# A change to a kernel

A Trainium2 kernel in raw Bass. Each change is traced through the code before it is run; then its result is given, and at the end why.

## The inputs

From the reference program:

~~~python
kernel_name = 'mk_gnn_preln_d2_gnn_r16_6123b6'
~~~

The reference program's inputs, by name, type and shape:

~~~text
x: float32 [3125, 256]
src: int32 [100000]
dst: int32 [100000]
edge_weight: float32 [100000]
L0_gnn_W1: float32 [256, 256]
L0_gnn_b1: float32 [256]
L0_gnn_g1: float32 [256]
L0_gnn_be1: float32 [256]
L0_gnn_W2: float32 [256, 256]
L0_gnn_b2: float32 [256]
L0_gnn_g2: float32 [256]
L0_gnn_be2: float32 [256]
L0_gnn_Wp: float32 [256, 256]
L0_gnn_bp: float32 [256]
L1_gnn_W1: float32 [256, 512]
L1_gnn_attn_l1: float32 [8, 64]
L1_gnn_attn_r1: float32 [8, 64]
L1_gnn_W2: float32 [512, 256]
L1_gnn_attn_l2: float32 [1, 256]
L1_gnn_attn_r2: float32 [1, 256]
~~~

## The kernel

This version passes the check below. Parts that the changes do not touch are left out, as marked.

~~~python
from contextlib import ExitStack
import concourse.bass as bass
from concourse import mybir
F32 = mybir.dt.float32
I32 = mybir.dt.int32
BF16 = mybir.dt.bfloat16
ALU = mybir.AluOpType
ACT = mybir.ActivationFunctionType
AX = mybir.AxisListType.X
P = 128
N = 3125
NB = 25
NP = NB * P
LAST = N - (NB - 1) * P
E = 100000
CH = 256
NC = 391
EP = NC * CH
J = EP // P
EFULL = (P - 1) * J
NS = E // CH + NB
D = 256
BIG = 1.0e30
EPS = 1e-5
class Eng:
    def __init__(self, sem):
        self.sem, self.n, self.q, self.seen = sem, 0, [], {}
    def need(self, *toks):
        for t in toks:
            if t is None:
                continue
            sem, v = t
            if self.seen.get(id(sem), 0) < v:
                self.seen[id(sem)] = v
                self.q.append(lambda e, sem=sem, v=v: e.wait_ge(sem, v))
    def do(self, f, *toks):
        self.need(*toks)
        self.n += 1
        self.q.append(lambda e: f(e).then_inc(self.sem, 1))
        return self.sem, self.n
    def raw(self, f, *toks):
        self.need(*toks)
        self.q.append(f)
    def replay(self, e):
        for f in self.q:
            f(e)
class Landing:
    def __init__(self, sem):
        self.sem, self.n = sem, 0
    def go(self, eng, f, *toks):
        eng.need(*toks)
        self.n += 16
        eng.q.append(lambda e: f(e).then_inc(self.sem, 16))
        return self.sem, self.n
def program(nc, x, src, dst, ew, w1, b1, g1, be1, w2, b2, g2, be2, wp, bp,
            gw1, al1, ar1, gw2, al2, ar2, out):
    ctx = ExitStack()
    with ctx:
        def sb(name, shape, dt=F32):
            return ctx.enter_context(nc.sbuf_tensor(name, shape, dt))
        def psum(name, shape):
            return ctx.enter_context(nc.psum_tensor(name, shape, F32))
        def sem(name):
            return ctx.enter_context(nc.semaphore(name))
        def dram(name, shape, dt=F32):
            return nc.dram_tensor(name, shape, dt).ap()
        V, T, A, G, S = (Eng(sem(f"s_{n}")) for n in "vtags")
        lands = {}
        def land(name):
            if name not in lands:
                lands[name] = Landing(sem(f"l_{name}"))
            return lands[name]
        t0 = dram("t0", [NP, D])
        t1 = dram("t1", [NP, D])
        t2 = dram("t2", [NP, 2 * D])
        t3 = dram("t3", [NP, D])
        el_d = dram("el_d", [NP, 8])
        el2_d = dram("el2_d", [NP, 1])
        h_d = dram("h_d", [EP, 8])
        h2_d = dram("h2_d", [EP, 1])
        ex_d = dram("ex_d", [NC, P, 16])
        ex2_d = dram("ex2_d", [NC, P, 2])
        es_d = dram("es_d", [NC, CH], I32)
        ed_d = dram("ed_d", [NC, CH], I32)
        edp_d = dram("edp_d", [EP + 2], I32)
        ewt_d = dram("ewt_d", [NC, CH])
        a0 = sb("a0", [P, 13000])
        a1 = sb("a1", [P, NB, D])
        xres = sb("xres", [P, NB, D])
        a3 = sb("a3", [P, 6400])
        src_n = sb("src_n", [P, J], I32)
        dst_n = sb("dst_n", [P, J], I32)
        w_n = a3[:, 1000:1000 + J]
        nh = sb("nh", [P, J])
        negh = sb("negh", [P, J])
        negt = sb("negt", [P, J])
        dl = sb("dl", [P, 2, 512])
        ndl = sb("ndl", [P, 2, 512])
        wsl = sb("wsl", [P, 2, 512])
        srci = sb("srci", [P, 2, 512], I32)
        br = sb("br", [4, P], I32)
        cr = sb("cr", [4, P], I32)
        w1s = sb("w1s", [P, 2, D])
        w2s = sb("w2s", [P, 2, D])
# ... lines 105 to 108 left out
        att1 = sb("att1", [P, 2, 512])
        att2 = sb("att2", [P, 2, D])
        iota = sb("iota", [P, P])
        iotab = sb("iotab", [P, P], BF16)
        ident = sb("ident", [P, P])
        ones = sb("ones", [P, P])
        upper = sb("upper", [P, P])
        ioc = sb("ioc", [P, 32])
        sio = sb("sio", [P, 4])
        small = sb("small", [P, 512])
        smalli = sb("smalli", [P, 64], I32)
        ends = sb("ends", [1, 2], I32)
        oh = sb("oh", [P, 4, 2, P])
        oht = sb("oht", [P, 2, P])
        exb = sb("exb", [P, 8, 16])
        yt = sb("yt", [P, 2, 512])
        stat = sb("stat", [P, NB, 6])
        mv = sb("mv", [P, NB, 2])
        rstd = sb("rstd", [P, NB])
        nmr = sb("nmr", [P, NB])
        elr = sb("elr", [P, NB, 16])
        den = sb("den", [P, NB, 8])
        sidx = sb("sidx", [P, NB], I32)
        deg = sb("deg", [P, NB])
        acol = sb("acol", [P, 4])
        ct = sb("ct", [8, 2, P + 1])
        cin = sb("cin", [P, 8])
        big0, big1 = psum("big0", [P, 1024]), psum("big1", [P, 1024])
        pbig = [big0, big1]
        tp = [psum("tp0", [P, 512]), psum("tp1", [P, 512])]
        mp = [psum("mp0", [P, 512]), psum("mp1", [P, 512])]
        def bc(ap, shape):
            return ap.to_broadcast(shape)
        c_i = G.do(lambda e: e.iota(iota[:, :], [[1, P]], base=0, channel_multiplier=0, allow_small_or_imprecise_dtypes=True))
        c_ib = G.do(lambda e: e.iota(iotab[:, :], [[1, P]], base=0, channel_multiplier=0, allow_small_or_imprecise_dtypes=True))
        c_ic = G.do(lambda e: e.iota(ioc[:, :], [[1, 32]], base=0, channel_multiplier=0, allow_small_or_imprecise_dtypes=True))
        c_s = G.do(lambda e: e.iota(sio[:, :], [[P, 4]], base=0, channel_multiplier=1, allow_small_or_imprecise_dtypes=True))
        c_z = G.do(lambda e: e.memset(ident[:, :], 0.0))
        c_id = G.do(lambda e: e.affine_select(out=ident[:, :], in_=ident[:, :], compare_op=ALU.not_equal, fill=1.0, base=0,
                                              pattern=[[-1, P]], channel_multiplier=1), c_z)
        c_on = G.do(lambda e: e.memset(ones[:, :], 1.0))
        c_zu = G.do(lambda e: e.memset(upper[:, :], 0.0))
        c_up = G.do(lambda e: e.affine_select(out=upper[:, :], in_=upper[:, :], compare_op=ALU.is_ge, fill=1.0, base=0,
                                              pattern=[[-1, P]], channel_multiplier=1), c_zu)
        ce = G.do(lambda e: e.memset(ends[:, 0:1], -1))
        ce = G.do(lambda e: e.memset(ends[:, 1:2], 5000), ce)
        m1 = V.do(lambda e: e.memset(dst_n[:, :], 4000))
        m2 = V.do(lambda e: e.memset(src_n[:, :], 0))
        m3 = V.do(lambda e: e.memset(w_n, 0.0))
        m4 = V.do(lambda e: e.memset(xres[:, NB - 1, :], 0.0))
        def nat(t, d, name, dep):
            lt = None
            for lo, p0, pn in ((0, 0, P - 1), (EFULL, P - 1, 1)):
                n = J if pn > 1 else E - EFULL
                lt = land(name).go(S, lambda e, lo=lo, p0=p0, pn=pn, n=n: e.dma_start(
                    t[p0:p0 + pn, 0:n], d[lo:lo + pn * n].rearrange("(p n) -> p n", n=n)), dep)
            return lt
        d_dst = nat(dst_n, dst, "dst", m1)
        half = 12
        d_x = land("x").go(S, lambda e: e.dma_start(xres[:, 0:half, :], x[0:half * P, :].rearrange("(b p) n -> p b n", p=P)))
        d_src = nat(src_n, src, "src", m2)
        d_w = nat(w_n, ew, "w", m3)
        land("x").go(S, lambda e: e.dma_start(xres[:, half:NB - 1, :], x[half * P:(NB - 1) * P, :].rearrange("(b p) n -> p b n", p=P)))
# ... lines 172 to 189 left out
        cnt = small[:, 0:NB]
# ... lines 191 to 213 left out
        for i, (name, d, dep) in enumerate((("rs", es_d, d_es), ("rd", ed_d, d_ed), ("rw", ewt_d, d_ew))):
# ... lines 215 to 231 left out
        for f, dep, tab in ((rsf, v_rs, srci), (rdf, v_rd, dl), (a0[:, 2048:3072], rows["rw"], wsl)):
# ... lines 233 to 242 left out
        for i, (q, tab) in enumerate(((bs, br), (cs, cr))):
            t = T.do(lambda e, q=q, i=i: e.transpose(banks[i][0:4, 0:P], q, ident[:, :]), v_tab)
            v_reg = V.do(lambda e, i=i, tab=tab: e.tensor_copy(tab[:, :], banks[i][0:4, 0:P]), t)
        def stats(b, ap, *deps):
            s = V.do(lambda e: e.bn_stats(stat[:, b, :], ap), *deps)
            return V.do(lambda e: e.bn_aggr(mv[:, b, :], stat[:, b, :]), s)
        def scales(dep):
            s = V.do(lambda e: e.tensor_scalar(nmr[:, :], mv[:, :, 1], EPS, None, ALU.add), dep)
            s = A.do(lambda e: e.activation(rstd[:, :], nmr[:, :], ACT.Sqrt), s)
            s = V.do(lambda e: e.reciprocal(rstd[:, :], rstd[:, :]), s)
            s = V.do(lambda e: e.tensor_tensor(nmr[:, :], mv[:, :, 0], rstd[:, :], ALU.mult), s)
            return V.do(lambda e: e.tensor_scalar(nmr[:, :], nmr[:, :], -1.0, None, ALU.mult), s)
        def norm(b, o, i, func, *deps):
            return A.do(lambda e: e.activation(o, i, func, bias=nmr[:, b:b + 1], scale=rstd[:, b:b + 1]), *deps)
        GRP = 5
        def store(t, name, b, tok):
            if b % GRP == GRP - 1:
                return land(name).go(S, lambda e: e.dma_start(
                    t[(b - GRP + 1) * P:(b + 1) * P, :].rearrange("(b p) n -> p b n", p=P), a1[:, b - GRP + 1:b + 1, :]), tok)
            return None
        for b in range(NB):
            v = stats(b, xres[:, b, :], d_x)
        v = scales(v)
        for b in range(NB):
            a = norm(b, a1[:, b, :], xres[:, b, :], ACT.Relu, v)
            tab_ready = store(t0, "t0", b, a) or None
        NR = 6
        ring_free = [None] * 8
        oh_free = [None] * 4
        ps_free = [None, None]
        ex_free = [None] * 8
        regs = {}
        def block_of(e, s):
            if s % 4 == 0:
                if "b" not in regs:
                    regs["b"] = [e.alloc_register(f"rb{i}") for i in range(4)]
                k = s // P
                e.load(regs["b"], br[k:k + 1, s % P:s % P + 4])
            return e.snap(regs["b"][s % 4], min_val=0, max_val=NB - 1)
        def chunk_of(e, s):
            if s % 4 == 0:
                if "c" not in regs:
                    regs["c"] = [e.alloc_register(f"rc{i}") for i in range(4)]
                k = s // P
                e.load(regs["c"], cr[k:k + 1, s % P:s % P + 4])
            return e.snap(regs["c"][s % 4], min_val=0, max_val=NC - 1)
        def aggregate(name, table, mode, acc, start, side=None):
            F = 512 if mode == "heads" else 256
            W = {"weights": 256, "heads": 520, "one": 257}[mode]
            nr = NR
            exd = {"heads": ex_d, "one": ex2_d}.get(mode)
            ew_ = 16 if mode == "heads" else 2
            pend = None
            done = start
            for s in range(NS):
                r = s % nr
                buf = [a3[:, (2 * r + k) * 512:(2 * r + k) * 512 + F] for k in range(2)]
                if exd is not None:
                    q = s % 8
                    x_in = land(f"ex{q}").go(S, lambda e, s=s, q=q: e.dma_start(
                        exb[:, q, 0:ew_], exd[bass.ds(chunk_of(e, s), 1), :, :].rearrange("o p f -> (o p) f")), ex_free[q], start, v_reg)
                for k in range(2):
                    g_in = land(f"g{r}").go(G, lambda e, s=s, k=k, buf=buf: e.indirect_dma_start(
                        out=buf[k], out_offset=None, in_=table,
                        in_offset=bass.IndirectOffsetOnAxis(ap=srci[:, k, s:s + 1], axis=0)), ring_free[r], start, v_tab)
                so = s % 4
                oks = []
                for k in range(2):
                    o = oh[:, so, k, :]
                    if mode == "heads":
                        a = A.do(lambda e, s=s, k=k: e.activation(oht[:, k, :], iota[:, :], ACT.Abs, bias=ndl[:, k, s:s + 1]),
                                 v_ndl, c_i, oh_free[so])
                        ok = A.do(lambda e, k=k, o=o: e.activation(o, oht[:, k, :], ACT.Relu, bias=1.0, scale=-1.0), a)
                    else:
                        sc = wsl[:, k, s:s + 1] if mode == "weights" else exb[:, s % 8, k:k + 1]
                        ok = V.do(lambda e, s=s, k=k, o=o, sc=sc: e.tensor_scalar(o, iota[:, :], dl[:, k, s:s + 1], sc, ALU.is_equal, ALU.mult),
                                  v_tab, c_i, oh_free[so], x_in if exd is not None else None)
                    oks.append(ok)
                if mode == "heads":
                    for k in range(2):
                        bv = buf[k].rearrange("p (h d) -> p h d", h=8)
                        mk = V.do(lambda e, k=k, bv=bv, s=s: e.tensor_tensor(
                            bv, bv, bc(exb[:, s % 8, 8 * k:8 * k + 8].rearrange("p (h o) -> p h o", o=1), [P, 8, 64]), ALU.mult), g_in, x_in)
                        oks.append(mk)
                if pend is not None:
                    done = pend()
                pp = pbig[s % 2]
                t = None
                for k in range(2):
                    t = T.do(lambda e, pp=pp, so=so, k=k, buf=buf: e.matmul(pp[:, 0:F], oh[:, so, k, :], buf[k], start=(k == 0), stop=(k == 1)),
                             *oks, g_in, ps_free[s % 2])
                if mode != "weights":
                    for k in range(2):
                        rhs = exb[:, s % 8, 8 * k:8 * k + 8] if mode == "heads" else ones[:, 0:1]
                        off = 512 if mode == "heads" else 256
                        t = T.do(lambda e, pp=pp, so=so, k=k, rhs=rhs, off=off: e.matmul(
                            pp[:, 512:512 + W - off], oh[:, so, k, :], rhs, start=(k == 0), stop=(k == 1)), x_in)
                ring_free[r] = t
                oh_free[so] = t
                if exd is not None:
                    ex_free[s % 8] = t
                def evac(s=s, t=t, pp=pp):
                    def add(e):
                        b = block_of(e, s)
                        d = acc[:, bass.ds(b * W, W)]
                        if mode == "one":
                            d = acc[:, bass.ds(b * W, 256)]
                            return e.tensor_tensor(d, d, pp[:, 0:256], ALU.add)
                        return e.tensor_tensor(d, d, pp[:, 0:W], ALU.add)
                    tok = V.do(add, t, done, v_reg)
                    if mode == "one":
                        def add2(e):
                            b = e.snap(regs["b"][s % 4], min_val=0, max_val=NB - 1)
                            d = acc[:, bass.ds(b * W + 256, 1)]
                            return e.tensor_tensor(d, d, pp[:, 512:513], ALU.add)
                        tok = V.do(add2)
                    ps_free[s % 2] = tok
                    return tok
                pend = evac
                if side is not None:
                    side(s)
            return pend()
        dn = [0]
        tfree, mfree, yfree = [None, None], [None, None], [None, None]
        def dense(inp, K, ws, Nc, dep, extra=0):
            i = dn[0] % 2
            dn[0] += 1
            for k in range(K):
                t = T.do(lambda e, k=k: e.transpose(tp[i][:, P * k:P * (k + 1)], inp[:, P * k:P * (k + 1)], ident[:, :]),
                         dep, c_id, tfree[i])
            c = A.do(lambda e: e.activation(yt[:, i, 0:P * K], tp[i][:, 0:P * K], ACT.Copy), t, yfree[i])
            tfree[i] = c
            for k in range(K):
                t = T.do(lambda e, k=k: e.matmul(mp[i][:, 0:Nc], yt[:, i, P * k:P * (k + 1)], ws[:, k, 0:Nc],
                                                 start=(k == 0), stop=(k == K - 1)), c, d_wt, mfree[i])
            if extra:
                for k in range(K):
                    t = T.do(lambda e, k=k: e.matmul(pbig[i][:, 0:extra], yt[:, i, P * k:P * (k + 1)], ws[:, k, Nc:Nc + extra],
                                                     start=(k == 0), stop=(k == K - 1)))
            yfree[i] = t
            return i, t
        a1f = a1[:, :, :].rearrange("p b n -> p (b n)")
        hb = a0[:, 6400:12800].rearrange("p (b n) -> p b n", n=D)
        lo = a0[:, 0:J]
        hi = a0[:, 800:800 + J]
        dti = a0[:, 1600:1600 + J].bitcast(I32)
        ohl = a0[:, 2400:2400 + 2 * 1024].bitcast(BF16).rearrange("p (u j d) -> p u j d", u=2, j=16)
        ohh = a0[:, 5000:5000 + 2 * 256].bitcast(BF16).rearrange("p (u j d) -> p u j d", u=2, j=16)
        hst = {"free": [None, None], "t": None}
        def bits():
            v = V.do(lambda e: e.tensor_scalar(dti, dst_n[:, :], 127, None, ALU.bitwise_and), v_reg)
            v = V.do(lambda e: e.tensor_copy(lo, dti), v)
            v = V.do(lambda e: e.tensor_scalar(dti, dst_n[:, :], 7, None, ALU.arith_shift_right), v)
            hst["v"] = V.do(lambda e: e.tensor_copy(hi, dti), v)
# ... lines 397 to 412 left out
        d_t0 = land("t0").sem, land("t0").n
        tok = aggregate("l0", t0, "weights", a1f, d_t0, histogram)
# ... lines 415 to 424 left out
        tfree[0] = tfree[1] = mfree[0] = v_sidx
        def conv_dense(tok, ws, ib, last):
            for b in range(NB):
                i, t = dense(a1[:, b, :], 2, ws, D, tok)
                v = V.do(lambda e, i=i, b=b: e.tensor_tensor(hb[:, b, :], mp[i][:, 0:D], vec[:, ib, :], ALU.add), t)
                mfree[i] = v
                v = stats(b, hb[:, b, :], v)
            v = scales(v)
            toks = []
            for b in range(NB):
                a = norm(b, hb[:, b, :], hb[:, b, :], ACT.Identity, v)
                g = V.do(lambda e, b=b: e.tensor_tensor(hb[:, b, :], hb[:, b, :], vec[:, ib + 1, :], ALU.mult), a)
                toks.append(V.do(lambda e, b=b: e.tensor_tensor(hb[:, b, :], hb[:, b, :], vec[:, ib + 2, :], ALU.add), g))
            outs = []
            for b in range(NB):
                outs.append(A.do(lambda e, b=b: e.activation(a1[:, b, :], hb[:, b, :], ACT.Gelu), toks[b]))
                if last is not None:
                    store(last, "t1", b, outs[-1])
            return outs
        conv_dense(tok, w1s, 0, t1)
        d_t1 = land("t1").sem, land("t1").n
        dpn = a0[:, 0:J].bitcast(I32)
        dnn = a0[:, 800:800 + J].bitcast(I32)
        def flags():
            land("dp").go(S, lambda e: e.dma_start(dpn, edp_d[0:EP].rearrange("(p n) -> p n", n=J)), d_edp, tok)
            l = land("dp").go(S, lambda e: e.dma_start(dnn, edp_d[2:EP + 2].rearrange("(p n) -> p n", n=J)), d_edp, tok)
            V.do(lambda e: e.tensor_tensor(nh[:, :], dst_n[:, :], dpn, ALU.is_equal), l)
            v = V.do(lambda e: e.tensor_tensor(negt[:, :], dst_n[:, :], dnn, ALU.is_equal))
            V.do(lambda e: e.tensor_scalar(negh[:, :], nh[:, :], BIG, -BIG, ALU.mult, ALU.add), v)
            v = V.do(lambda e: e.tensor_scalar(negt[:, :], negt[:, :], BIG, -BIG, ALU.mult, ALU.add), v)
            for i, q in enumerate((nh, negh, negt)):
                v2 = V.do(lambda e, i=i, q=q: e.tensor_reduce(acol[:, i:i + 1], q[:, :], AX, ALU.min), v)
            return v2
        v_fl = flags()
        z = V.do(lambda e: e.memset(a3[:, :], 0.0), tok)
        land("hz").go(S, lambda e: e.dma_start(h_d.rearrange("e h -> (e h)").rearrange("(p n) -> p n", p=P), a3[:, 0:J * 8]), z)
        d_hz = land("hz").go(S, lambda e: e.dma_start(h2_d.rearrange("e h -> (e h)").rearrange("(p n) -> p n", p=P), a3[:, 0:J]), z)
        ring_free[0:NR] = [d_hz] * NR
        f = v_fl
        for k in range(2):
            for i in range(2):
                f = V.do(lambda e, k=k, i=i: e.tensor_tensor(a0[:, 2000:2512], gw1s[:, k, 0:512], att1[:, i, :], ALU.mult), d_wt, f)
                f = V.do(lambda e, k=k, i=i: e.tensor_reduce(gw1s[:, k, 512 + 8 * i:520 + 8 * i],
                                                             a0[:, 2000:2512].rearrange("p (h d) -> p h d", h=8), AX, ALU.add), f)
        for k in range(4):
            for i in range(2):
                f = V.do(lambda e, k=k, i=i: e.tensor_tensor(a0[:, 2000:2256], gw2s[:, k, 0:D], att2[:, i, :], ALU.mult), f)
                f = V.do(lambda e, k=k, i=i: e.tensor_reduce(gw2s[:, k, D + i:D + i + 1], a0[:, 2000:2256], AX, ALU.add), f)
        v_fold = f
        tok = aggregate("l1", t1, "weights", a1f, d_t1)
        outs = conv_dense(tok, w2s, 3, None)
        for b in range(NB):
            i, t = dense(a1[:, b, :], 2, wps, D, outs[b])
            v = V.do(lambda e, i=i, b=b: e.tensor_tensor(hb[:, b, :], mp[i][:, 0:D], vec[:, 6, :], ALU.add), t)
            mfree[i] = v
            v = V.do(lambda e, b=b: e.tensor_tensor(xres[:, b, :], xres[:, b, :], hb[:, b, :], ALU.add), v)
            v = stats(b, xres[:, b, :], v)
        v = scales(v)
        stage = a3[:, 0:2048].rearrange("p (u n) -> p u n", n=512)
        sfree = [None] * 4
        for b in range(NB):
            a = norm(b, a1[:, b, :], xres[:, b, :], ACT.Relu, v)
            i, t = dense(a1[:, b, :], 2, gw1s, 512, a, 16)
            T.need(v_fold)
            u = b % 4
            c = V.do(lambda e, i=i, u=u: e.tensor_copy(stage[:, u, :], mp[i][:, :]), t, sfree[u])
            c = V.do(lambda e, i=i, b=b: e.tensor_copy(elr[:, b, :], pbig[i][:, 0:16]))
            mfree[i] = c
            sfree[u] = land(f"st{u}").go(S, lambda e, b=b, u=u: e.dma_start(t2[b * P:(b + 1) * P, :], stage[:, u, :]), c)
        d_el = land("el").go(S, lambda e: e.dma_start(el_d.rearrange("(b p) h -> p b h", p=P), elr[:, :, 0:8]), c)
        t2_ready = list(sfree)
        for u in range(4):
            ring_free[u] = sfree[u]
        def carry(lcol, acolumn, H, op0, op1, init, back, dep):
            t = T.do(lambda e: e.transpose(tp[0][0:H, 0:P], lcol, ident[:, :]), dep)
            t = T.do(lambda e: e.transpose(tp[1][0:H, 0:P], bc(acolumn, [P, H]), ident[:, :]), v_fl)
            v = V.do(lambda e: e.tensor_copy(ct[0:H, 0, 0:P], tp[1][0:H, 0:P]), t)
            v = V.do(lambda e: e.memset(ct[0:H, 1, :], init), v)
            if not back:
                v = V.do(lambda e: e.tensor_tensor_scan(ct[0:H, 1, 1:P + 1], ct[0:H, 0, 0:P], tp[0][0:H, 0:P], init, op0, op1), v)
                c = ct[0:H, 1, 0:P]
            else:
                v = V.do(lambda e: e.tensor_tensor_scan(ct[0:H, 1, 0:P][:, ::-1], ct[0:H, 0, 0:P][:, ::-1],
                                                        tp[0][0:H, 0:P][:, ::-1], init, op0, op1), v)
                c = ct[0:H, 1, 1:P + 1]
            t = T.do(lambda e: e.transpose(tp[0][:, 256:256 + H], c, ident[0:H, 0:H]), v)
            return V.do(lambda e: e.tensor_copy(cin[:, 0:H], tp[0][:, 256:256 + H]), t)
        def scan(H, o, i, f, ac, op0, op1, init, back, dep):
            st = -1 if back else 1
            v = dep
            for first in (True, False):
                for h in range(H):
                    ini = init if first else cin[:, h:h + 1]
                    vv = V.do(lambda e, h=h, ini=ini: e.tensor_tensor_scan(
                        o[:, :, h][:, ::st], f[:, ::st], i[:, :, h][:, ::st], ini, op0, op1), v)
                v = vv
                if first:
                    edge = 0 if back else J - 1
                    v = carry(o[:, edge, :], ac, H, op0, op1, init, back, v)
            return v
        def attention(H, eld, elsem, er_sb, hd, exd_flat, dep):
            elv = a0[:, 0:J * H].rearrange("p (j h) -> p j h", h=H)
            erv = a0[:, 6400:6400 + J * H].rearrange("p (j h) -> p j h", h=H)
            fv = a1f[:, 0:J * H].rearrange("p (j h) -> p j h", h=H)
            mvv = a3[:, 0:J * H].rearrange("p (j h) -> p j h", h=H)
            flat = [q for q in (a0[:, 0:J * H], a0[:, 6400:6400 + J * H], a1f[:, 0:J * H], a3[:, 0:J * H])]
            for b in range(NB):
                d = land(f"sc{H}").go(G, lambda e, b=b: e.indirect_dma_start(
                    out=hd, out_offset=bass.IndirectOffsetOnAxis(ap=sidx[:, b:b + 1], axis=0), in_=er_sb(b), in_offset=None,
                    bounds_check=EP - 1, oob_is_err=False), dep, v_sidx, d_hz)
            l = land(f"hl{H}").go(S, lambda e: e.dma_start(flat[1], hd.rearrange("e h -> (e h)").rearrange("(p n) -> p n", p=P)), d)
            for j in range(J):
                g = land(f"eg{H}").go(G, lambda e, j=j: e.indirect_dma_start(
                    out=elv[:, j, :], out_offset=None, in_=eld,
                    in_offset=bass.IndirectOffsetOnAxis(ap=src_n[:, j:j + 1], axis=0)), elsem)
            v = scan(H, mvv, erv, nh, acol[:, 0:1], ALU.mult, ALU.add, 0.0, False, l)
            v = scan(H, fv, elv, negh, acol[:, 1:2], ALU.add, ALU.max, -BIG, False, (V.need(g), v)[1])
            v = scan(H, erv, fv, negt, acol[:, 2:3], ALU.add, ALU.max, -BIG, True, v)
            v = V.do(lambda e: e.tensor_tensor(flat[1], flat[1], flat[3], ALU.add), v)
            v = V.do(lambda e: e.scalar_tensor_tensor(out=flat[1], in0=flat[1], scalar=0.2, in1=flat[1], op0=ALU.mult, op1=ALU.max), v)
            v = V.do(lambda e: e.tensor_tensor(flat[0], flat[0], flat[3], ALU.add), v)
            v = V.do(lambda e: e.scalar_tensor_tensor(out=flat[0], in0=flat[0], scalar=0.2, in1=flat[0], op0=ALU.mult, op1=ALU.max), v)
            v = V.do(lambda e: e.tensor_tensor(flat[0], flat[0], flat[1], ALU.subtract), v)
            a = A.do(lambda e: e.activation(flat[2], flat[0], ACT.Exp), v)
            return land(f"exs{H}").go(S, lambda e: e.dma_start(exd_flat, flat[2]), a), a
        d_ex, a = attention(8, el_d, d_el, lambda b: elr[:, b, 8:16], h_d,
                            ex_d.rearrange("c p f -> (c p f)").rearrange("(p n) -> p n", p=P), c)
        acc1 = a0[:, :]
        z = V.do(lambda e: e.memset(acc1, 0.0), a)
        G.need(a, *t2_ready)
        for i in range(2):
            ps_free[i] = mfree[i]
        tok = aggregate("g1", t2, "heads", acc1, d_ex)
        a13 = acc1.rearrange("p (b w) -> p b w", w=520)
        rden = a1f[:, 0:200].rearrange("p (b h) -> p b h", h=8)
        v = V.do(lambda e: e.tensor_scalar(den[:, :, :], a13[:, :, 512:520], 1e-30, None, ALU.max), tok)
        v = V.do(lambda e: e.reciprocal(den[:, :, :], den[:, :, :]), v)
        t3_st = a1
        etmp = a3[:, 0:4096].rearrange("p (u n) -> p u n", n=512)
        v0 = v
        for b in range(NB):
            u = 2 * (b % 4)
            blk = a13[:, b, 0:512].rearrange("p (h d) -> p h d", h=8)
            v = V.do(lambda e, b=b, blk=blk: e.tensor_tensor(blk, blk, bc(den[:, b, :].rearrange("p (h o) -> p h o", o=1), [P, 8, 64]), ALU.mult), v0)
            v = V.do(lambda e, b=b, u=u: e.tensor_scalar(etmp[:, u, :], a13[:, b, 0:512], 0.0, None, ALU.min), v)
            a = A.do(lambda e, u=u: e.activation(etmp[:, u + 1, :], etmp[:, u, :], ACT.Exp), v)
            v = V.do(lambda e, b=b: e.tensor_scalar(a13[:, b, 0:512], a13[:, b, 0:512], 0.0, -1.0, ALU.max, ALU.add), v)
            v = V.do(lambda e, b=b, u=u: e.tensor_tensor(a13[:, b, 0:512], a13[:, b, 0:512], etmp[:, u + 1, :], ALU.add), a, v)
            i, t = dense(a13[:, b, 0:512], 4, gw2s, D, v, 2)
            c = V.do(lambda e, i=i, b=b: e.tensor_copy(a1[:, b, :], mp[i][:, 0:D]), t)
            c = V.do(lambda e, i=i, b=b: e.tensor_copy(elr[:, b, 0:2], pbig[i][:, 0:2]))
            mfree[i] = c
            store(t3, "t3", b, c)
        d_t3 = land("t3").sem, land("t3").n
        d_el2 = land("el2").go(S, lambda e: e.dma_start(el2_d.rearrange("(b p) h -> p b h", p=P), elr[:, :, 0:1], allow_slow_non_contiguous=True), c)
        V.need(d_t3)
        G.need(c)
        d_ex2, a = attention(1, el2_d, d_el2, lambda b: elr[:, b, 1:2], h2_d,
                             ex2_d.rearrange("c p f -> (c p f)").rearrange("(p n) -> p n", p=P), c)
        acc2 = a0[:, 0:NB * 257]
        z = V.do(lambda e: e.memset(acc2, 0.0), a)
        G.need(a)
        for i in range(2):
            ps_free[i] = mfree[i]
        S.need(d_t3)
        G.need(d_t3)
        tok = aggregate("g2", t3, "one", acc2, d_ex2)
        a23 = acc2.rearrange("p (b w) -> p b w", w=257)
        v = V.do(lambda e: e.tensor_scalar(deg[:, :], a23[:, :, 256], 1e-30, None, ALU.max), tok)
        v = V.do(lambda e: e.reciprocal(deg[:, :], deg[:, :]), v)
        v0 = v
        for b in range(NB):
            v = V.do(lambda e, b=b: e.scalar_tensor_tensor(out=a1[:, b, :], in0=a23[:, b, 0:D], scalar=deg[:, b:b + 1], in1=xres[:, b, :],
                                                           op0=ALU.mult, op1=ALU.add), v0)
            if b < NB - 1 and b % 6 == 5:
                land("out").go(S, lambda e, b=b: e.dma_start(out[(b - 5) * P:(b + 1) * P, :].rearrange("(b p) n -> p b n", p=P),
                                                             a1[:, b - 5:b + 1, :]), v)
        fin = land("out").go(S, lambda e: e.dma_start(out[(NB - 1) * P:N, :], a1[0:LAST, NB - 1, :]), v)
        S.need(fin)
        block = ctx.enter_context(nc.Block())
        @block.sync
        def _(e):
            S.replay(e)
        @block.gpsimd
        def _(e):
            G.replay(e)
        @block.scalar
        def _(e):
            A.replay(e)
        @block.vector
        def _(e):
            V.replay(e)
        @block.tensor
        def _(e):
            T.replay(e)
_INS = ["x", "src", "dst", "edge_weight", "L0_gnn_W1", "L0_gnn_b1", "L0_gnn_g1", "L0_gnn_be1", "L0_gnn_W2", "L0_gnn_b2",
        "L0_gnn_g2", "L0_gnn_be2", "L0_gnn_Wp", "L0_gnn_bp", "L1_gnn_W1", "L1_gnn_attn_l1", "L1_gnn_attn_r1", "L1_gnn_W2",
        "L1_gnn_attn_l2", "L1_gnn_attn_r2"]
_OUTS = [((N, D), "float32")]
def kernel(**inputs):
# ... lines 625 to 630 left out
    for name in _INS:
        a = _np.ascontiguousarray(inputs[name])
        arrays[f"in_{name}_dram"] = a
        args.append(nc.dram_tensor(f"in_{name}_dram", a.shape, _mybir.dt.from_np(a.dtype), kind="ExternalInput").ap())
    for i, (shape, dtype) in enumerate(_OUTS):
        dt = _mybir.dt.from_np(_np.dtype(dtype))
        args.append(nc.dram_tensor(f"out_{i}_dram", shape, dt, kind="ExternalOutput").ap())
# ... lines 638 to 642 left out
~~~

## The check

Each version is built for the chip and then run in the instruction-level simulator with its race detector on. The run must end, and the outputs must be finite and agree with the reference within bounds. A version can fail by a data race, a semaphore race, a deadlock, NaN or inf, wrong values, a read of memory that it has not written, or a refusal by the build. The simulator fills memory that was never written with NaN and refuses most reads of bytes that still belong to an earlier tile.

## Change 1, to the kernel above

~~~diff
--- before.py
+++ after.py
@@ -19,6 +19,7 @@
 J = EP // P
 EFULL = (P - 1) * J
 NS = E // CH + NB
+NG = (J + 15) // 16
 D = 256
 BIG = 1.0e30
 EPS = 1e-5
@@ -84,6 +85,9 @@
         ed_d = dram("ed_d", [NC, CH], I32)
         edp_d = dram("edp_d", [EP + 2], I32)
         ewt_d = dram("ewt_d", [NC, CH])
+        trlo_d = dram("trlo_d", [J, P], BF16)
+        ot_d = dram("ot_d", [P, J * P], BF16)
+        hm_d = dram("hm_d", [P, J * NB], BF16)
         a0 = sb("a0", [P, 13000])
         a1 = sb("a1", [P, NB, D])
         xres = sb("xres", [P, NB, D])
@@ -115,6 +119,7 @@
         upper = sb("upper", [P, P])
         ioc = sb("ioc", [P, 32])
         sio = sb("sio", [P, 4])
+        pidx = sb("pidx", [P, 1])
         small = sb("small", [P, 512])
         smalli = sb("smalli", [P, 64], I32)
         ends = sb("ends", [1, 2], I32)
@@ -133,16 +138,17 @@
         acol = sb("acol", [P, 4])
         ct = sb("ct", [8, 2, P + 1])
         cin = sb("cin", [P, 8])
-        big0, big1 = psum("big0", [P, 1024]), psum("big1", [P, 1024])
-        pbig = [big0, big1]
-        tp = [psum("tp0", [P, 512]), psum("tp1", [P, 512])]
-        mp = [psum("mp0", [P, 512]), psum("mp1", [P, 512])]
+        ps = psum("ps", [P, 8 * 512])
+        pbig = [ps[:, 1024 * i:1024 * (i + 1)] for i in range(3)]
+        tp = [ps[:, 512 * i:512 * (i + 1)] for i in (4, 5)]
+        mp = [ps[:, 512 * i:512 * (i + 1)] for i in (6, 7)]
         def bc(ap, shape):
             return ap.to_broadcast(shape)
         c_i = G.do(lambda e: e.iota(iota[:, :], [[1, P]], base=0, channel_multiplier=0, allow_small_or_imprecise_dtypes=True))
         c_ib = G.do(lambda e: e.iota(iotab[:, :], [[1, P]], base=0, channel_multiplier=0, allow_small_or_imprecise_dtypes=True))
         c_ic = G.do(lambda e: e.iota(ioc[:, :], [[1, 32]], base=0, channel_multiplier=0, allow_small_or_imprecise_dtypes=True))
         c_s = G.do(lambda e: e.iota(sio[:, :], [[P, 4]], base=0, channel_multiplier=1, allow_small_or_imprecise_dtypes=True))
+        c_pi = G.do(lambda e: e.iota(pidx[:, :], [[1, 1]], base=0, channel_multiplier=1, allow_small_or_imprecise_dtypes=True))
         c_z = G.do(lambda e: e.memset(ident[:, :], 0.0))
         c_id = G.do(lambda e: e.affine_select(out=ident[:, :], in_=ident[:, :], compare_op=ALU.not_equal, fill=1.0, base=0,
                                               pattern=[[-1, P]], channel_multiplier=1), c_z)
@@ -265,11 +271,11 @@
         v = scales(v)
         for b in range(NB):
             a = norm(b, a1[:, b, :], xres[:, b, :], ACT.Relu, v)
-            tab_ready = store(t0, "t0", b, a) or None
+            store(t0, "t0", b, a)
         NR = 6
         ring_free = [None] * 8
         oh_free = [None] * 4
-        ps_free = [None, None]
+        ps_free = [None] * 3
         ex_free = [None] * 8
         regs = {}
         def block_of(e, s):
@@ -292,7 +298,7 @@
             nr = NR
             exd = {"heads": ex_d, "one": ex2_d}.get(mode)
             ew_ = 16 if mode == "heads" else 2
-            pend = None
+            pend = []
             done = start
             for s in range(NS):
                 r = s % nr
@@ -324,13 +330,13 @@
                         mk = V.do(lambda e, k=k, bv=bv, s=s: e.tensor_tensor(
                             bv, bv, bc(exb[:, s % 8, 8 * k:8 * k + 8].rearrange("p (h o) -> p h o", o=1), [P, 8, 64]), ALU.mult), g_in, x_in)
                         oks.append(mk)
-                if pend is not None:
-                    done = pend()
-                pp = pbig[s % 2]
+                if len(pend) == 2:
+                    done = pend.pop(0)()
+                pp = pbig[s % 3]
                 t = None
                 for k in range(2):
                     t = T.do(lambda e, pp=pp, so=so, k=k, buf=buf: e.matmul(pp[:, 0:F], oh[:, so, k, :], buf[k], start=(k == 0), stop=(k == 1)),
-                             *oks, g_in, ps_free[s % 2])
+                             *oks, g_in, ps_free[s % 3])
                 if mode != "weights":
                     for k in range(2):
                         rhs = exb[:, s % 8, 8 * k:8 * k + 8] if mode == "heads" else ones[:, 0:1]
@@ -356,12 +362,14 @@
                             d = acc[:, bass.ds(b * W + 256, 1)]
                             return e.tensor_tensor(d, d, pp[:, 512:513], ALU.add)
                         tok = V.do(add2)
-                    ps_free[s % 2] = tok
+                    ps_free[s % 3] = tok
                     return tok
-                pend = evac
+                pend.append(evac)
                 if side is not None:
                     side(s)
-            return pend()
+            for f in pend:
+                done = f()
+            return done
         dn = [0]
         tfree, mfree, yfree = [None, None], [None, None], [None, None]
         def dense(inp, K, ws, Nc, dep, extra=0):
@@ -471,7 +479,46 @@
                 f = V.do(lambda e, k=k, i=i: e.tensor_tensor(a0[:, 2000:2256], gw2s[:, k, 0:D], att2[:, i, :], ALU.mult), f)
                 f = V.do(lambda e, k=k, i=i: e.tensor_reduce(gw2s[:, k, D + i:D + i + 1], a0[:, 2000:2256], AX, ALU.add), f)
         v_fold = f
-        tok = aggregate("l1", t1, "weights", a1f, d_t1)
+        slo = a0[:, 4000:4000 + J]
+        shi = a0[:, 4800:4800 + J]
+        sti = a0[:, 5600:5600 + J].bitcast(I32)
+        trb = a0[:, 2600:2600 + 448].bitcast(BF16).rearrange("p (g e) -> p g e", e=P)
+        v = V.do(lambda e: e.tensor_scalar(sti, src_n[:, :], 127, None, ALU.bitwise_and), v_fold)
+        v = V.do(lambda e: e.tensor_copy(slo, sti), v)
+        v = V.do(lambda e: e.tensor_scalar(sti, src_n[:, :], 7, None, ALU.arith_shift_right), v)
+        v_shi = V.do(lambda e: e.tensor_copy(shi, sti), v)
+        v = v_shi
+        for g in range(7):
+            n = min(P, J - P * g)
+            t = T.do(lambda e, g=g, n=n: e.transpose(tp[g // 4][0:n, P * (g % 4):P * (g % 4 + 1)], slo[:, P * g:P * g + n], ident[:, :]), v)
+        for g in range(7):
+            n = min(P, J - P * g)
+            v = V.do(lambda e, g=g, n=n: e.tensor_copy(trb[0:n, g, :], tp[g // 4][0:n, P * (g % 4):P * (g % 4 + 1)]), t)
+        d_tr = land("tr").go(S, lambda e: e.dma_start(trlo_d[0:6 * P, :].rearrange("(g j) e -> j g e", j=P), trb[:, 0:6, :]), v)
+        d_tr = land("tr").go(S, lambda e: e.dma_start(trlo_d[6 * P:J, :], trb[0:J - 6 * P, 6, :]), v)
+        tfree[0] = tfree[1] = ps_free[2] = v
+        obb = a0[:, 6400:8448].bitcast(BF16).rearrange("p (u n) -> p u n", u=2)
+        obo = a0[:, 8448:10496].bitcast(BF16).rearrange("p (u n) -> p u n", u=2)
+        obh = a0[:, 10496:10896].bitcast(BF16).rearrange("p (u j d) -> p u j d", u=2, d=NB)
+        otf = {"b": [None, None], "o": [None, None]}
+        def one_hots(s):
+            if s % 8 != 4 or s // 8 >= NG:
+                return
+            g = s // 8
+            jn = min(16, J - 16 * g)
+            u = g % 2
+            l = land(f"ob{u}").go(S, lambda e: e.dma_start(obb[:, u, 0:jn * P], trlo_d[16 * g:16 * g + jn, :].rearrange("j e -> (j e)").rearrange(
+                "(o n) -> o n", o=1).to_broadcast([P, jn * P])), d_tr, otf["b"][u])
+            v = V.do(lambda e: e.tensor_scalar(obo[:, u, 0:jn * P], obb[:, u, 0:jn * P], pidx[:, :], None, ALU.is_equal), l, c_pi, otf["o"][u])
+            otf["b"][u] = v
+            v = V.do(lambda e: e.tensor_tensor(obh[:, u, 0:jn, :], bc(iotab[:, 0:NB].rearrange("p (o d) -> p o d", o=1), [P, jn, NB]),
+                                               bc(shi[:, 16 * g:16 * g + jn].rearrange("p (j o) -> p j o", o=1), [P, jn, NB]), ALU.is_equal), v_shi)
+            land(f"oo{u}").go(S, lambda e: e.dma_start(ot_d[:, 2048 * g:2048 * g + jn * P], obo[:, u, 0:jn * P]), v)
+            otf["o"][u] = land(f"oo{u}").go(S, lambda e: e.dma_start(hm_d[:, 400 * g:400 * g + jn * NB], obh[:, u, 0:jn, :].rearrange("p j d -> p (j d)")), v)
+        tok = aggregate("l1", t1, "weights", a1f, d_t1, one_hots)
+        S.need(*otf["o"])
+        V.need(*otf["o"])
+        A.need(*otf["o"])
         outs = conv_dense(tok, w2s, 3, None)
         for b in range(NB):
             i, t = dense(a1[:, b, :], 2, wps, D, outs[b])
@@ -495,6 +542,9 @@
         t2_ready = list(sfree)
         for u in range(4):
             ring_free[u] = sfree[u]
+        V.need(*sfree)
+        S.need(*sfree)
+        t2_land = c
         def carry(lcol, acolumn, H, op0, op1, init, back, dep):
             t = T.do(lambda e: e.transpose(tp[0][0:H, 0:P], lcol, ident[:, :]), dep)
             t = T.do(lambda e: e.transpose(tp[1][0:H, 0:P], bc(acolumn, [P, H]), ident[:, :]), v_fl)
@@ -522,7 +572,51 @@
                     edge = 0 if back else J - 1
                     v = carry(o[:, edge, :], ac, H, op0, op1, init, back, v)
             return v
-        def attention(H, eld, elsem, er_sb, hd, exd_flat, dep):
+        tbl = sb("tbl", [P, 3, 200], BF16)
+        def lookup(H, elv, el_sb, groups, dep):
+            el = el_sb.rearrange("p b h -> p h b")
+            W = H * NB
+            tv = [tbl[:, i, 0:W].rearrange("p (h b) -> p h b", h=H) for i in range(3)]
+            r = a1f[:, 0:W].rearrange("p (h b) -> p h b", h=H)
+            v = V.do(lambda e: e.tensor_copy(tv[0], el), dep)
+            v = V.do(lambda e: e.tensor_tensor(r, el, tv[0], ALU.subtract), v)
+            v = V.do(lambda e: e.tensor_copy(tv[1], r), v)
+            v = V.do(lambda e: e.tensor_tensor(r, r, tv[1], ALU.subtract), v)
+            v_t = V.do(lambda e: e.tensor_copy(tv[2], r), v)
+            NU = 4
+            ot = a3[:, 0:1024 * NU].bitcast(BF16).rearrange("p (u n) -> p u n", u=NU)
+            hm = a3[:, 1024 * NU:1224 * NU].bitcast(BF16).rearrange("p (u j d) -> p u j d", u=NU, d=NB)
+            tmp = a1f[:, 400:400 + 1600].rearrange("p (u n) -> p u n", u=2)
+            per, stride = (4, 256) if H == 8 else (16, 32)
+            tf, of, pf = [v_t, v_t], [dep] * NU, [v_t] * 3
+            cnt = [0]
+            def part(g, u, q, m, l):
+                b, c = cnt[0] % 3, cnt[0] % 2
+                cnt[0] += 1
+                pp = pbig[b][:, 0:per * stride].rearrange("p (t w) -> p t w", w=stride)
+                for i in range(m):
+                    for k in range(3):
+                        t = T.do(lambda e, i=i, k=k: e.matmul(pp[:, i, 0:W], ot[:, u, (q + i) * P:(q + i + 1) * P], tbl[:, k, 0:W],
+                                                              start=(k == 0), stop=(k == 2)), l, v_t, pf[b])
+                tv4 = tmp[:, c, 0:m * W].rearrange("p (t h d) -> p t h d", t=m, d=NB)
+                v = V.do(lambda e: e.tensor_tensor(tv4, pp[:, 0:m, 0:W].rearrange("p t (h d) -> p t h d", d=NB),
+                                                   bc(hm[:, u, q:q + m, :].rearrange("p t (o d) -> p t o d", o=1), [P, m, H, NB]),
+                                                   ALU.mult), t, l, tf[c])
+                pf[b] = of[u] = v
+                j0 = 16 * g + q
+                tf[c] = V.do(lambda e: e.tensor_reduce(elv[:, j0:j0 + m, :].rearrange("p t h -> p (t h)"),
+                                                       tmp[:, c, 0:m * W].rearrange("p (x d) -> p x d", d=NB), AX, ALU.add), v)
+            def group(g):
+                jn = min(16, J - 16 * g)
+                u = g % NU
+                land(f"ot{u}").go(S, lambda e: e.dma_start(ot[:, u, 0:jn * P], ot_d[:, 2048 * g:2048 * g + jn * P]), of[u])
+                l = land(f"ot{u}").go(S, lambda e: e.dma_start(hm[:, u, 0:jn, :].rearrange("p j d -> p (j d)"), hm_d[:, 400 * g:400 * g + jn * NB]))
+                for q in range(0, jn, per):
+                    part(g, u, q, min(per, jn - q), l)
+            for g in range(groups):
+                group(g)
+            return tf[0], tf[1]
+        def attention(H, eld, elsem, el_sb, er_sb, hd, exd_flat, dep, groups, look):
             elv = a0[:, 0:J * H].rearrange("p (j h) -> p j h", h=H)
             erv = a0[:, 6400:6400 + J * H].rearrange("p (j h) -> p j h", h=H)
             fv = a1f[:, 0:J * H].rearrange("p (j h) -> p j h", h=H)
@@ -533,11 +627,14 @@
                     out=hd, out_offset=bass.IndirectOffsetOnAxis(ap=sidx[:, b:b + 1], axis=0), in_=er_sb(b), in_offset=None,
                     bounds_check=EP - 1, oob_is_err=False), dep, v_sidx, d_hz)
             l = land(f"hl{H}").go(S, lambda e: e.dma_start(flat[1], hd.rearrange("e h -> (e h)").rearrange("(p n) -> p n", p=P)), d)
-            for j in range(J):
+            toks = lookup(H, elv, el_sb, groups, look)
+            g = None
+            for j in range(16 * groups, J):
                 g = land(f"eg{H}").go(G, lambda e, j=j: e.indirect_dma_start(
                     out=elv[:, j, :], out_offset=None, in_=eld,
                     in_offset=bass.IndirectOffsetOnAxis(ap=src_n[:, j:j + 1], axis=0)), elsem)
-            v = scan(H, mvv, erv, nh, acol[:, 0:1], ALU.mult, ALU.add, 0.0, False, l)
+            V.need(*toks, l)
+            v = scan(H, mvv, erv, nh, acol[:, 0:1], ALU.mult, ALU.add, 0.0, False, toks[0])
             v = scan(H, fv, elv, negh, acol[:, 1:2], ALU.add, ALU.max, -BIG, False, (V.need(g), v)[1])
             v = scan(H, erv, fv, negt, acol[:, 2:3], ALU.add, ALU.max, -BIG, True, v)
             v = V.do(lambda e: e.tensor_tensor(flat[1], flat[1], flat[3], ALU.add), v)
@@ -547,19 +644,17 @@
             v = V.do(lambda e: e.tensor_tensor(flat[0], flat[0], flat[1], ALU.subtract), v)
             a = A.do(lambda e: e.activation(flat[2], flat[0], ACT.Exp), v)
             return land(f"exs{H}").go(S, lambda e: e.dma_start(exd_flat, flat[2]), a), a
-        d_ex, a = attention(8, el_d, d_el, lambda b: elr[:, b, 8:16], h_d,
-                            ex_d.rearrange("c p f -> (c p f)").rearrange("(p n) -> p n", p=P), c)
+        S.need(c)
+        d_ex, a = attention(8, el_d, d_el, elr[:, :, 0:8], lambda b: elr[:, b, 8:16], h_d,
+                            ex_d.rearrange("c p f -> (c p f)").rearrange("(p n) -> p n", p=P), c, 35, t2_land)
         acc1 = a0[:, :]
         z = V.do(lambda e: e.memset(acc1, 0.0), a)
         G.need(a, *t2_ready)
-        for i in range(2):
-            ps_free[i] = mfree[i]
+        ps_free[:] = [mfree[0], mfree[1], None]
         tok = aggregate("g1", t2, "heads", acc1, d_ex)
         a13 = acc1.rearrange("p (b w) -> p b w", w=520)
-        rden = a1f[:, 0:200].rearrange("p (b h) -> p b h", h=8)
         v = V.do(lambda e: e.tensor_scalar(den[:, :, :], a13[:, :, 512:520], 1e-30, None, ALU.max), tok)
         v = V.do(lambda e: e.reciprocal(den[:, :, :], den[:, :, :]), v)
-        t3_st = a1
         etmp = a3[:, 0:4096].rearrange("p (u n) -> p u n", n=512)
         v0 = v
         for b in range(NB):
@@ -579,13 +674,12 @@
         d_el2 = land("el2").go(S, lambda e: e.dma_start(el2_d.rearrange("(b p) h -> p b h", p=P), elr[:, :, 0:1], allow_slow_non_contiguous=True), c)
         V.need(d_t3)
         G.need(c)
-        d_ex2, a = attention(1, el2_d, d_el2, lambda b: elr[:, b, 1:2], h2_d,
-                             ex2_d.rearrange("c p f -> (c p f)").rearrange("(p n) -> p n", p=P), c)
+        d_ex2, a = attention(1, el2_d, d_el2, elr[:, :, 0:1], lambda b: elr[:, b, 1:2], h2_d,
+                             ex2_d.rearrange("c p f -> (c p f)").rearrange("(p n) -> p n", p=P), c, NG, d_t3)
         acc2 = a0[:, 0:NB * 257]
         z = V.do(lambda e: e.memset(acc2, 0.0), a)
         G.need(a)
-        for i in range(2):
-            ps_free[i] = mfree[i]
+        ps_free[:] = [mfree[0], mfree[1], None]
         S.need(d_t3)
         G.need(d_t3)
         tok = aggregate("g2", t3, "one", acc2, d_ex2)
~~~

### Trace

1. Hunks in order:
   - `NG` is added. With J = 391*256/128 = 782, NG = 797//16 = 49.
   - DRAM `trlo_d`, `ot_d` and `hm_d` are added, all bf16.
   - SBUF `pidx` [P,1] is added.
   - PSUM becomes one tensor `ps`. `pbig` takes three 2-bank slices (banks 0-1, 2-3, 4-5), `tp` is banks 4 and 5, and `mp` is 6 and 7. So `pbig[2]` aliases `tp`.
   - iota `c_pi` is added, and `tab_ready` is dropped.
   - `aggregate` rotates three PSUM slots and delays `evac` by two trips.
   - Before l1, source low bits are transposed and stored. During l1, `one_hots` writes one-hot matrices to DRAM.
   - Waits are added after l1 and after t2. `tbl` and `lookup` are added.
   - `attention` uses `lookup` for 35 groups, then for 49. `ps_free` is reset.

2. SBUF, in bytes per partition.
   - a0 52000, a1/xres/a3 76800, five J tensors 15640, the four [2,512] tables 16384, br/cr 1024, w1s/w2s 4096: 165944.
   - The hidden weights, by their use: wps 2048, gw1s 4224, gw2s 4128, vec about 7168-9216.
   - att 6144, iota through upper 2304, ioc to ends 2456, oh/oht/exb/yt 9728, the rest 4680: about 208824-210872 before the change.
   - The change adds 1200 + 4, giving at most about 212076 of about 212,800. That is close. The hidden vec has indices 0 to 6 in use, so 7168 and a total near 210028 is the reading taken; alignment of the few tiny tensors adds little. PSUM is 8*512*4 = 16 KiB exactly.

3. Slot rotation. At s=0 and s=1 nothing is evacuated. At s=2, `pend.pop(0)()` evacuates 0 while matmul 2 goes to slot 2. At s=3, evac 1 runs and matmul 3 waits `ps_free[0]`, which is evac 0. At s=414 (slot 0), `pend` keeps two entries, and `for f in pend: done = f()` runs 413 then 414. Each evac reads the current `done`, so accumulator adds stay chained. Registers: `block_of` is called in order of s, and `add2` directly follows its `add`. Does any V instruction wait on a later one? Matmul s needs evac s-3, queued on trip s-1, before the masks of s. No cycle.

4. Does `pbig[2]` collide with `tp` users?
   - Weights mode writes columns 0:256, so bank 4.
   - Before l0, V reads `banks`; matmuls of l0 wait V tokens `ok` issued after `v_reg`, and V's counter reaches them only after the earlier ones.
   - Before l1, A reads `tp` in `dense`, but T's own later matmul waited `c`, so T is already past it. The `slo` transposes follow on T, and `ps_free[2] = v` covers V's reads of them.
   - Before g1 and g2, `None` for slot 2 leans on `*oks`. In heads mode `mk` is a V token after all of attention; in one mode `ok` is V as well. `carry`'s reads are covered.
   - In l0, `histogram` runs as the side job, and its bank is in the left-out lines. If it holds a running sum in `tp[0]`, it would be lost. `mfree[0] = v_sidx` suggests `mp[0]` is used too, but it does not settle the matter.

5. Transposing `slo`. It holds a0[4000:4782], `shi` 4800:5582, `sti` 5600:6382, `trb` 2600:3048 (7*128 bf16 = 448 words). None overlap each other or the fold scratch 2000:2512. g=6 has n=14 and writes `tp[1][0:14, 256:384]`. All V copies wait the last transpose. Values up to 127 are exact in bf16. The two `tr` DMAs share a semaphore, but only the total 32 is awaited, which the Trainium skill (DMA page) requires for both to have landed.

6. `one_hots` trips: s=4 gives g=0, s=12 gives g=1 and u=1, and s=388 gives g=48 with jn=14. Columns end at 98304+1792 = 100096 = J*P, and 19200+350 = 19550 = J*NB. The buffers lie in a0[6400:10896], over `hb`.
   - Is the last Gelu reading `hb` done? S issued the b=24 t1 store after `outs[24]`, so S is past it before issuing `ob`; V writes `obo` only after `l`.
   - At g=2, S waits `otf["b"][0]`, and V waits `otf["o"][0]` before rewriting `obo`. `obh` follows on V behind that same wait.
   - `iotab` and `pidx` come from G at counts 2 and 5; `c_pi` covers both.
   - `oo{u}` receives two increments, and only the second's total is awaited.
   - Closures hold per-call g, jn and u, so no late binding.

7. After l1, `V.need(*otf["o"])` and the A wait precede rewriting `hb`. `S.need(*otf["o"])` precedes every read of `ot_d` and `hm_d`. The two tokens are the final totals of both semaphores, so all 49 groups have landed.

8. `lookup` values. Edge (e,j) has low bits in `trlo_d[j,e]`. `obo[p, j*128+e]` is 1 where p equals them. The product gives out[e,(h,b)] = el[low,b,h]; the mask `hm[e,j,b]` selects b = src>>7, and the reduce sums over d. That is el[src]. Three bf16 parts of a float32 value leave an error near float32 rounding, and PSUM accumulates float32.

9. PSUM use in `lookup`. H=8: stride 256, 4 tiles, two per bank, each 200 columns within its bank. H=1: 16*32 = 512, one bank. Could `start` of tile i+1 damage tile i? The PSUM page of the Trainium skill says it clears bits and not data; tile i's three matmuls are already issued, so nothing later accumulates there. Both matmul operands are bf16, and V has one PSUM input. The mask multiply needs three free dimensions (t,h,d), which fits the 3-D pattern form. `tmp` holds m*W = 800 per slot, exactly. Slot `b` cycles three with `pf`, `c` cycles two with `tf`.

10. `ot` loads. `ot` is a3[0:4096], `hm` a3[4096:4896]. Old `stage` stores read a3[0:2048]; `S.need(*sfree)` comes first. At g=4, S waits `of[0]`, the V token of group 0's last part, which itself waited T's last matmul. So neither T nor V still reads. In round two `dep` is `d_t3`, after all etmp work. `r` and `tmp` overwrite a1f after `c` or `d_t3`, when T's reads and t3 stores are over. `tbl` is rewritten in round two only after V waited the old matmuls.

11. `attention`. 35 groups cover j 0-559; G gathers 560-781, disjoint columns, waiting `d_el`. With NG the range(784,782) is empty, `g` stays None and `need` skips it. The `el2` store then has no waiter, yet nothing reads `el2_d` and `elr` is not rewritten. S order is `hl`, then `ot`; `hl` waits only G's scatters, which wait on `c`, `v_sidx` and `d_hz`. No deadlock.

12. Weighing: no printed line fails. The riskiest new access is `pbig[2]` over `tp`, closed in g1 and g2 by `*oks` and in l1 by `ps_free[2] = v`. What remains is the unseen histogram bank, the near-full SBUF and the unawaited `el2` store. The forecast is a pass.

Verdict before the run: it passes the check (chance of passing: 80 in 100).

### Result

The version passed the check.

## Why change 1 passed

A near version failed with a data race:

~~~text
RaceCondition: Single-core race (core 0)
WRITE(a0) without proper synchronization with prior op READ(a0) that updates l_oo0 to 784, but this WRITE only waited on l_oo0 >= 768. The prior op is SDMA packets on HWDGE queue of SP (qSPDynamicHW) engines 0,1,2,3,4,5,6,7,8,9,10,11,12,13,14,15 (#192 on engine 0).
Prior Instruction I-316 :  SP DMACopy wait:S[s_v]>=2897 out=[dt.bfloat16@ot_d_set+98304:[[100096, 128], [1, 1792]]] in=[dt.bfloat16@a0_set+16896:[[26000, 128], [1, 1792]]] queue=qSPDynamicHW mode=Copy oob_is_err=True cce_op=AluOpType.bypass single_packet=False ant_dge_precooked=True  update:S[l_oo0]+=16
[cut]
~~~

From that version to this one:

~~~diff
--- before.py
+++ after.py
@@ -518,4 +518,6 @@
         tok = aggregate("l1", t1, "weights", a1f, d_t1, one_hots)
         S.need(*otf["o"])
+        V.need(*otf["o"])
+        A.need(*otf["o"])
         outs = conv_dense(tok, w2s, 3, None)
         for b in range(NB):
~~~

The tightest place is the reuse of `a0` after l1. `hb` is a0[6400:12800], and `obo` (8448:10496) and `obh` (10496:10896) lie inside it. Their last store DMAs may still be reading when `conv_dense` writes `hb`.

Recount for slot 0: even g from 0 to 48 gives 25 groups, each adding 2*16, so `l_oo0` ends at 800. At g=48, V waited only for g=46's total, 24*32 = 768. The `ot_d` store of g=48 brings 784 and the `hm_d` store 800.

The message matches. The store writes at 98304 = 2048*48 with 1792 columns, and reads a0 at bf16 offset 16896 = 2*8448, which is `obo` slot 0. The unordered write had waited only for 768. The message as printed does not name the writer; likely it is V's add into `hb` at b=8, since 6400 + 8*256 = 8448.

The near version keeps `S.need(*otf["o"])`, but that holds back only S. `V.need(*otf["o"])` and `A.need(*otf["o"])` make the two writers of `hb` wait for 800, and for 768 on `l_oo1` (24 groups).

The deciding rule is in the DMA skill page: only the full increment means that a DMA has finished. The message applies it to these bytes.

On a chip. No chip run of this version is shown, and a pass in the simulator leaves that open.

The trace in hindsight. Step 7 decided the case: it names the V and A waits before `hb` is rewritten and says the tokens are "the final totals of both semaphores", which recount to 800 and 768. It does not work out that V's own earlier wait stopped at 768, the gap that the near version exposes.

Step 4 rested on left-out lines for the histogram's bank, and step 2 on a guess for `vec`. The pass settles both for the build and the simulator, along with the unawaited `el2` store of step 11.

To carry over. When a side job's DMA staging buffers share SBUF with a later phase's output, check that each write there is ordered after the last store's completion, for instance by a wait for its full semaphore total, either the writer's own or one passed before the issue of something the writer waits for; a wait on the issuing queue alone, or the wait from the previous slot reuse alone, does not cover it.
